# Zeroing the PSUM group-sum banks from the Vector engine in the final steps of the first two graph-convolution layers

A Trainium2 kernel in raw Bass, reviewed for correctness before it was run.

## The reference

~~~python
import numpy as np
import jax
import jax.numpy as jnp
def _softmax(x, axis=-1):
    return jax.nn.softmax(x, axis=axis)
def _gelu(x):
    return jax.nn.gelu(x, approximate=True)
def _silu(x):
    return jax.nn.silu(x)
def _sigmoid(x):
    return jax.nn.sigmoid(x)
def _layernorm(x, axis=-1, eps=1e-05):
    m = jnp.mean(x, axis=axis, keepdims=True)
    v = jnp.var(x, axis=axis, keepdims=True)
    return (x - m) / jnp.sqrt(v + eps)
def _scatter_add(tgt, idx, src, axis=0):
    return tgt.at[idx].add(src)
def _segment_sum(src, seg, n):
    return jax.ops.segment_sum(src, seg, n)
kernel_name = 'mk_gnn_resnorm_d2_gnn_r16_10d177'
def setup_inputs(seed: int=0):
    np.random.seed(seed)
    _w = jnp.asarray
    def _rec_inputs():
        import jax
        import jax.numpy as jnp
        _gk = jax.random.key(seed)
        x = -0.000202 + 1 * jax.random.normal(jax.random.fold_in(_gk, 1), (6250, 128), jnp.float32)
        _s = jax.random.randint(jax.random.fold_in(_gk, 2), (100000,), 0, 6250, jnp.int32)
        _d = jax.random.randint(jax.random.fold_in(_gk, 3), (100000,), 0, 6250, jnp.int32)
        _loop = jnp.arange(6250, dtype=jnp.int32)
        src = jnp.concatenate([_s, _d, _loop])
        dst = jnp.concatenate([_d, _s, _loop])
        _o = jnp.argsort(dst, stable=True)
        src = src[_o]
        dst = dst[_o]
        edge_type_4 = jax.random.randint(jax.random.fold_in(_gk, 12), (206250,), 0, 4, jnp.int32)
        edge_weight = jax.random.uniform(jax.random.fold_in(_gk, 13), (206250,), jnp.float32, 0.0, 0.999999)
        return (x, src, dst, edge_type_4, edge_weight)
    x, src, dst, edge_type_4, edge_weight = _rec_inputs()
    def _L0_gnn_setup():
        import jax, jax.numpy as jnp
        import numpy as np
        N_TYPES = 4
        NEG_SLOPE = 0.01
        def _conv(x, row, col, edge_type, edge_weight, W, b):
            N = x.shape[0]
            deg = jax.ops.segment_sum(jnp.ones(col.shape[0], dtype=x.dtype), col, num_segments=N)
            deg_inv_sqrt = jnp.where(deg > 0, deg ** (-0.5), jnp.zeros((), x.dtype))
            norm = deg_inv_sqrt[row] * deg_inv_sqrt[col] * edge_weight
            xw = jnp.einsum('ni,tio->tno', x, W)
            x_j = xw[edge_type, col] * norm[:, None]
            out = jax.ops.segment_sum(x_j, row, num_segments=N) + b
            return jax.nn.leaky_relu(out, negative_slope=NEG_SLOPE)
        key = jax.random.key(seed)
        ks = jax.random.split(key, 10)
        N, d, E = (3125, 128, 625000)
        x = jax.random.normal(ks[0], (N, d), dtype=jnp.float32)
        edge_index = jax.random.randint(ks[1], (2, E), 0, N, dtype=jnp.int64 if jax.config.jax_enable_x64 else jnp.int32)
        edge_type = jax.random.randint(ks[2], (E,), 0, N_TYPES)
        edge_attr = jax.random.uniform(ks[3], (E,), dtype=jnp.float32)
        bound = float(np.sqrt(6.0 / (d + d)))
        W1 = jax.random.uniform(ks[4], (N_TYPES, d, d), minval=-bound, maxval=bound, dtype=jnp.float32)
        W2 = jax.random.uniform(ks[5], (N_TYPES, d, d), minval=-bound, maxval=bound, dtype=jnp.float32)
        W3 = jax.random.uniform(ks[6], (N_TYPES, d, d), minval=-bound, maxval=bound, dtype=jnp.float32)
        b1 = jnp.zeros((d,), jnp.float32)
        b2 = jnp.zeros((d,), jnp.float32)
        b3 = jnp.zeros((d,), jnp.float32)
        return {'x': x, 'edge_index': edge_index, 'edge_type': edge_type, 'edge_attr': edge_attr, 'W1': W1, 'b1': b1, 'W2': W2, 'b2': b2, 'W3': W3, 'b3': b3}
    _L0_gnn_all = _L0_gnn_setup()
    _L0_gnn_in = {k: v for k, v in _L0_gnn_all.items() if k in ('W1', 'b1', 'W2', 'b2', 'W3', 'b3')}
    del _L0_gnn_all
    def _L1_gnn_setup():
        import jax, jax.numpy as jnp
        import numpy as np
        N_NODES = 3125
        N_EDGES = 100000
        IN_CH = 128
        OUT_CH = 64
        HEADS = 2
        NEG_SLOPE = 0.2
        key = jax.random.key(seed)
        ks = jax.random.split(key, 8)
        x = jax.random.normal(ks[0], (N_NODES, IN_CH), dtype=jnp.float32)
        edge_index = jax.random.randint(ks[1], (2, N_EDGES), 0, N_NODES, dtype=jnp.int64)
        edge_weight = jax.random.uniform(ks[2], (N_EDGES,), dtype=jnp.float32)
        W = jax.random.normal(ks[3], (IN_CH, HEADS * OUT_CH), dtype=jnp.float32) * (1.0 / np.sqrt(IN_CH))
        att_src = jax.random.normal(ks[4], (HEADS, OUT_CH), dtype=jnp.float32) * (1.0 / np.sqrt(OUT_CH))
        att_dst = jax.random.normal(ks[5], (HEADS, OUT_CH), dtype=jnp.float32) * (1.0 / np.sqrt(OUT_CH))
        bias = jnp.zeros((HEADS * OUT_CH,), dtype=jnp.float32)
        return {'x': x, 'edge_index': edge_index, 'edge_weight': edge_weight, 'W': W, 'att_src': att_src, 'att_dst': att_dst, 'bias': bias}
    _L1_gnn_all = _L1_gnn_setup()
    _L1_gnn_in = {k: v for k, v in _L1_gnn_all.items() if k in ('W', 'att_src', 'att_dst', 'bias')}
    del _L1_gnn_all
    return {'x': x, 'src': src, 'dst': dst, 'edge_type_4': edge_type_4, 'edge_weight': edge_weight, 'L0_gnn_W1': _L0_gnn_in['W1'], 'L0_gnn_b1': _L0_gnn_in['b1'], 'L0_gnn_W2': _L0_gnn_in['W2'], 'L0_gnn_b2': _L0_gnn_in['b2'], 'L0_gnn_W3': _L0_gnn_in['W3'], 'L0_gnn_b3': _L0_gnn_in['b3'], 'L1_gnn_W': _L1_gnn_in['W'], 'L1_gnn_att_src': _L1_gnn_in['att_src'], 'L1_gnn_att_dst': _L1_gnn_in['att_dst'], 'L1_gnn_bias': _L1_gnn_in['bias']}
def reference(x, src, dst, edge_type_4, edge_weight, L0_gnn_W1, L0_gnn_b1, L0_gnn_W2, L0_gnn_b2, L0_gnn_W3, L0_gnn_b3, L1_gnn_W, L1_gnn_att_src, L1_gnn_att_dst, L1_gnn_bias):
    import jax
    import jax.numpy as jnp
    def _L0_gnn_ref(x, edge_index, edge_type, edge_attr, W1, b1, W2, b2, W3, b3):
        import jax, jax.numpy as jnp
        import numpy as np
        N_TYPES = 4
        NEG_SLOPE = 0.01
        def _conv(x, row, col, edge_type, edge_weight, W, b):
            N = x.shape[0]
            deg = jax.ops.segment_sum(jnp.ones(col.shape[0], dtype=x.dtype), col, num_segments=N)
            deg_inv_sqrt = jnp.where(deg > 0, deg ** (-0.5), jnp.zeros((), x.dtype))
            norm = deg_inv_sqrt[row] * deg_inv_sqrt[col] * edge_weight
            xw = jnp.einsum('ni,tio->tno', x, W)
            x_j = xw[edge_type, col] * norm[:, None]
            out = jax.ops.segment_sum(x_j, row, num_segments=N) + b
            return jax.nn.leaky_relu(out, negative_slope=NEG_SLOPE)
        row, col = (edge_index[0], edge_index[1])
        z1 = _conv(x, row, col, edge_type, edge_attr, W1, b1)
        z2 = _conv(z1, row, col, edge_type, edge_attr, W2, b2)
        z3 = _conv(z2, row, col, edge_type, edge_attr, W3, b3)
        return (x + z1 + z2 + z3) / 4
    def _L1_gnn_ref(x, edge_index, edge_weight, W, att_src, att_dst, bias):
        import jax, jax.numpy as jnp
        import numpy as np
        N_NODES = 3125
        N_EDGES = 100000
        IN_CH = 128
        OUT_CH = 64
        HEADS = 2
        NEG_SLOPE = 0.2
        x_masked = x * (x != 0.0).astype(x.dtype)
        n = x.shape[0]
        xp = (x_masked @ W).reshape(n, HEADS, OUT_CH)
        loops = jnp.arange(n, dtype=edge_index.dtype)
        src = jnp.concatenate([edge_index[0], loops])
        dst = jnp.concatenate([edge_index[1], loops])
        a_src = jnp.einsum('nhc,hc->nh', xp, att_src)
        a_dst = jnp.einsum('nhc,hc->nh', xp, att_dst)
        alpha = jax.nn.leaky_relu(a_src[src] + a_dst[dst], NEG_SLOPE)
        m = jax.ops.segment_max(alpha, dst, num_segments=n)
        e = jnp.exp(alpha - m[dst])
        s = jax.ops.segment_sum(e, dst, num_segments=n)
        alpha = e / (s[dst] + 1e-16)
        msg = alpha[:, :, None] * xp[src]
        out = jax.ops.segment_sum(msg, dst, num_segments=n)
        return out.reshape(n, HEADS * OUT_CH) + bias
    edge_index = jnp.stack([src, dst])
    x = _layernorm(x + _L0_gnn_ref(x, edge_index, edge_type_4, edge_weight, L0_gnn_W1, L0_gnn_b1, L0_gnn_W2, L0_gnn_b2, L0_gnn_W3, L0_gnn_b3), axis=-1)
    x = _layernorm(x + _L1_gnn_ref(x, edge_index, edge_weight, L1_gnn_W, L1_gnn_att_src, L1_gnn_att_dst, L1_gnn_bias), axis=-1)
    return x
_drawn_inputs = setup_inputs
def setup_inputs(seed=0):
    import zlib
    import numpy as np
    out = dict(_drawn_inputs(seed))
    spreads = {'L0_gnn_b1': (0.0, 0.486),
     'L0_gnn_b2': (0.0, 2.0),
     'L0_gnn_b3': (0.0, 2.0),
     'L1_gnn_bias': (0.0, 0.1)}
    factors = {'edge_weight': 8.0,
     'L0_gnn_W1': 4.376,
     'L0_gnn_W2': 8.0,
     'L0_gnn_W3': 8.0,
     'L1_gnn_att_src': 3.029,
     'L1_gnn_att_dst': 4.972}
    for name, (base, spread) in spreads.items():
        noise = np.random.default_rng([zlib.crc32(name.encode()), seed]).standard_normal(out[name].shape)
        drawn = base * np.exp(spread * noise) if base else spread * noise
        out[name] = jnp.asarray(drawn.astype(out[name].dtype))
    for name, factor in factors.items():
        out[name] = (out[name] * factor).astype(out[name].dtype)
    return out
~~~

## The kernel before

This version passed the check below.

Parts that the change does not touch are left out, as marked.

~~~python
from contextlib import ExitStack
import concourse.bass as bass
from concourse import mybir
F32, BF16 = mybir.dt.float32, mybir.dt.bfloat16
I32, U32, U16 = mybir.dt.int32, mybir.dt.uint32, mybir.dt.uint16
ALU = mybir.AluOpType
ACT = mybir.ActivationFunctionType
AX = mybir.AxisListType
P = 128
N_NODES, D, N_EDGES, N_TYPES, HEADS = 6250, 128, 206250, 4, 2
HC = D // HEADS
NB = -(-N_NODES // P)
FULL, REST = N_NODES // P, N_NODES % P
PAD_NODE = NB * P
NBINS = NB + 1
COLS = -(-N_EDGES // P)
LAST_COLS = N_EDGES - (P - 1) * COLS
SPAN = 31
HIST = 26
BW = NB + 1
PARTS = 4
MARK = 1 << 13
GROUPS = [slice(g * 8, min((g + 1) * 8, SPAN)) for g in range(4)]
HALVES = [slice(0, 16), slice(16, SPAN)]
EDGES_PAD = P * COLS
BIG = 2.0 ** 100
NO_NODE = -1.0
# ... lines 28 to 37 left out
GAT = Plan(tiles=4, part=1, ring=8)
ROW = HEADS * (HC + 1) + HEADS
GAT_W = ROW + HEADS
C = 7
CHUNKS = [slice(c * C, (c + 1) * C) for c in range(NB // C)]
DIVIDED = [3, 4, 5]
DVE_LAST = 3
# ... lines 45 to 47 left out
SORT = Turns(COLS // SPAN, 4)
CH = 4
CCOLS = COLS // CH
CSPANS = SORT.steps // CH
TURN = SPAN
RING_TURNS = 3
RING = RING_TURNS * TURN
RB = 117
CSTEPS = 4 * RB
SLOT_TILES = CH * CSTEPS
GP = 4
ALL_GROUPS = SLOT_TILES // GP
GRP = Turns(ALL_GROUPS - 3, 9)
ADDS = GRP.steps + 1
DONE_FROM = (3 * CSTEPS + CCOLS) // GP
BATCHES = [range(0, 1)] + [range(n + 1, n + 1 + GP) for n in range(0, NB - 1, GP)]
NBATCH = len(BATCHES)
ROLL = 8
GAT_GROUPS = EDGES_PAD // (GAT.tiles * P)
AHEAD = BW - 2
SUBS = [(0, 7), (8, 15), (16, 23), (24, TURN - 1)]
FOURS = [range(t, min(t + 4, TURN)) for t in range(0, TURN, 4)]
assert len(FOURS) == ROLL
assert CCOLS == CSPANS * TURN and CSTEPS >= CCOLS + BW + 1 and GRP.steps % 3 == 0
assert GP * (DONE_FROM + 1) == 3 * CSTEPS + CCOLS + 1 and DONE_FROM + NBATCH < GRP.steps and NB % GP == 1
class Step:
    def __init__(self, plan, base, i=None):
        self.plan, self.base, self.i = plan, base, i
    def live(self, lag):
        return self.i is not None or 0 <= self.base + lag < self.plan.steps
    def slot(self, lag):
        return (self.base + lag) % self.plan.ring
    def at(self, lag, times=1, plus=0):
        c = (self.base + lag) * times + plus
        return c if self.i is None else self.i * (self.plan.ring * times) + c
    def landed(self, lag, earlier=0, dmas=1):
        c = 16 * dmas * ((self.base + lag) // self.plan.ring + 1 + earlier)
        return c if self.i is None else self.i * (16 * dmas) + c
def run_steps(eng, plan, behind, ahead, body, last=0):
    whole = (plan.steps - ahead - behind - last) // plan.ring
# ... lines 88 to 109 left out
def gnn_kernel(nc, x, src, dst, etype, weight, w1, b1, w2, b2, w3, b3, w_gat, att_src, att_dst,
               bias_gat, out):
    ctx = ExitStack()
    with ctx:
        def sb(name, shape, dt=F32, scope=ctx):
            return scope.enter_context(nc.sbuf_tensor(name, shape, dt))
        def sem(name):
            return ctx.enter_context(nc.semaphore(name))
        gcn_slots = nc.dram_tensor("gcn_slots", [SLOT_TILES * P, PARTS], BF16).ap()
        counted = nc.dram_tensor("counted", [P, 1], F32).ap()
        by_dst = [nc.dram_tensor(f"by_dst_{n}", [EDGES_PAD + GAT.tiles * P, 1], dt).ap()
                  for n, dt in (("src", I32), ("dst", F32))]
        gcn_tables = [nc.dram_tensor(f"gcn_table{n}", [NB * P * N_TYPES, D], F32).ap() for n in range(2)]
        gat_table = nc.dram_tensor("gat_table", [NB * P + 1, ROW], F32).ap()
# ... lines 124 to 130 left out
        ones = sb("ones", [P, P])
        zeros = sb("zeros", [P, NBINS], BF16)
        w_all = sb("w_all", [P, 3, N_TYPES * D])
        w_att = sb("w_att", [P, D])
# ... lines 135 to 253 left out
        T, R = GAT.tiles, GAT.ring
# ... lines 255 to 266 left out
        a_pair = sb("a_pair", [P, R, 2 * HEADS])
        a_drop = sb("a_drop", [P, R, HEADS])
        a_scale = sb("a_scale", [P, R, HEADS])
        a_z = sb("a_z", [P, R, T, HEADS])
        a_l = sb("a_l", [P, R, T, HEADS])
        state = sb("state", [P, NB, 3, HEADS])
        bank = [ctx.enter_context(nc.psum_tensor(f"bank{k}", [P, 512], F32)) for k in range(4)]
        wide = ctx.enter_context(nc.psum_tensor("wide", [P, 2, HEADS, T, P], F32))
        bank += [wide[:, k // 2, k % 2, :, :].rearrange("p t e -> p (t e)") for k in range(4)]
        s_const, s_fill, s_chain = sem("s_const"), sem("s_fill"), sem("s_chain")
        s_in = {n: sem(f"s_in_{n}") for n in ("src", "dst", "type", "weight", "x", "w", "bias", "next")}
        s_pads, s_dst, s_pair, s_paired = sem("s_pads"), sem("s_dst"), sem("s_pair"), sem("s_paired")
        s_plan, s_planned = sem("s_plan"), sem("s_planned")
        s_vals = sem("s_vals")
        s_wide = sem("s_wide")
        s_keys, s_total, s_upto, s_first, s_field = (sem(n) for n in ("s_keys", "s_total", "s_upto", "s_first", "s_field"))
        s_at, s_at2 = sem("s_at"), sem("s_at2")
        s_lower, s_ranked, s_picked, s_pos, s_pos2 = (sem(n) for n in ("s_lower", "s_ranked", "s_picked", "s_pos", "s_pos2"))
        s_val2, s_pv, s_packed, s_sums = sem("s_val2"), sem("s_pv"), sem("s_packed"), sem("s_sums")
        s_turned, s_run, s_wrote = sem("s_turned"), sem("s_run"), sem("s_wrote")
        s_key, s_fewer, s_node = sem("s_key"), sem("s_fewer"), sem("s_node")
        s_count, s_counted, s_list = sem("s_count"), sem("s_counted"), sem("s_list")
        s_tile, s_sel, s_flip = [sem(f"s_tile{c}") for c in range(CH)], sem("s_sel"), sem("s_flip")
        s_idx, s_rec = sem("s_idx"), sem("s_rec")
        s_idx0, s_flip0, s_field0, s_quarter = sem("s_idx0"), sem("s_flip0"), sem("s_field0"), sem("s_quarter")
        s_tiled, s_starts = sem("s_tiled"), sem("s_starts")
        s_gen, s_gend, s_gst, s_gsc = (sem(n) for n in ("s_gen", "s_gend", "s_gst", "s_gsc"))
        s_hot, s_cnt = sem("s_hot"), sem("s_cnt")
        s_sqrt = sem("s_sqrt")
        s_g = [sem(f"s_g{k}") for k in range(len(FOURS))]
        s_land, s_copied, s_ghot, s_gpe, s_gadd = (sem(n) for n in ("s_land", "s_copied", "s_ghot", "s_gpe", "s_gadd"))
        s_z = [sem(f"s_z{l}") for l in range(4)]
        s_tT = sem("s_tT")
        s_tc = sem("s_tc")
        s_tm = sem("s_tm")
        s_tr = sem("s_tr")
        s_tw = [sem(f"s_tw{k}") for k in range(4)]
        s_ln, s_ln2 = sem("s_ln"), sem("s_ln2")
        s_row = sem("s_row")
        s_third, s_added = sem("s_third"), sem("s_added")
        s_den, s_divided = sem("s_den"), sem("s_divided")
        s_one = sem("s_one")
        s_gtw = sem("s_gtw")
        s_el = [sem(f"s_el{k}") for k in range(R)]
        sa = {n: sem(f"sa_{n}") for n in ("lo", "miss", "cand", "T", "hotT", "scale", "node", "p", "msg",
                                          "pv", "add", "max", "m1", "m2", "m3", "m4", "m5", "e1", "e2",
                                          "e3", "pair")}
        s_ag = [sem(f"s_ag{k}") for k in range(R)]
        s_src = sem("s_src")
        s_apart = sem("s_apart")
        s_fin, s_last, s_out = sem("s_fin"), sem("s_last"), sem("s_out")
        step_col = bank[2][0:RB, 0:CH * 4]
        begun_blocks = wide[0:65, :, :, :, :].rearrange("p a h t e -> p (a h) (t e)")[:, :, 0:CSTEPS]
        iota_ps = bank[0][:, 0:P]
        p_ps = bank[3][:, 0:GAT.ring * GAT.tiles * HEADS].rearrange("p (r t h) -> p r t h", r=GAT.ring, t=GAT.tiles)
        def node_ps(j):
            return bank[2 - j % 2][:, 256:256 + GAT.tiles * 2 * HEADS]
        def pv_ps(j):
            return bank[1 + j % 2][:, 0:HEADS * (HC + 1)]
        acc_v = acc[:, :, 0:HEADS * (HC + 1)].rearrange("p b (h c) -> p b h c", h=HEADS)
        def sums_of(j):
            return bank[(2, 3, 5)[j % 3]]
        def spread(ap, shape):
            return ap.to_broadcast(shape)
        def product_bank(b):
            return bank[(1, 6, 7)[b % 3]][:, :]
        def turned(n):
            width = len(BATCHES[n])
            return nodeT[:, 0:width, :].rearrange("p b e -> p (b e)"), bank[4][:, 0:width * P]
        def turns(layer, n):
            return NB + (layer - 1) * NBATCH + n
        def plane_bank(c, n):
            return bank[(3 * c + n) % 8]
        def of_block(q, lag):
            return q.i is not None or 0 <= q.base + lag < NB
        block = ctx.enter_context(nc.Block())
        def tw_before(layer, k):
            return layer * len(range(k, NB, 4))
        @block.sync
        def _(sp):
            def load_edges(name, dram, tile):
                flat = dram.rearrange("(o n) -> o n", o=1)
                for low, high in ((0, P - 16), (P - 16, P - 1)):
                    part = flat[0:1, low * COLS:high * COLS].rearrange("o (p c) -> (o p) c", p=high - low)
                    sp.dma_start(tile[low:high, :], part).then_inc(s_in[name], 16)
                sp.dma_start(tile[P - 1:P, 0:LAST_COLS], flat[0:1, (P - 1) * COLS:]).then_inc(s_in[name], 16)
            sp.wait_ge(s_fill, 4)
            load_edges("dst", dst, dst_i)
            load_edges("src", src, src_i)
            load_edges("type", etype, type_i)
            load_edges("weight", weight, w_f)
            sp.wait_ge(s_fill, 5)
            sp.dma_start(xs[:, 0:FULL, :],
                         x[0:FULL * P, :].rearrange("(b p) f -> p b f", p=P)).then_inc(s_in["x"], 16)
            sp.dma_start(xs[0:REST, FULL, :], x[FULL * P:, :]).then_inc(s_in["x"], 16)
            for l, w in enumerate((w1, w2, w3)):
                sp.dma_start(w_all[:, l, :].rearrange("i (t o) -> i t o", t=N_TYPES),
                             w.rearrange("t i o -> i t o")).then_inc(s_in["w"], 16)
            sp.dma_start(w_att[:, :], w_gat).then_inc(s_in["w"], 16)
            for l, b in enumerate((b1, b2, b3, bias_gat)):
                sp.dma_start(bias[:, l, :], b.partition_broadcast(P)).then_inc(s_in["bias"], 16)
            for l, a in enumerate((att_src, att_dst)):
# ... lines 369 to 371 left out
            sp.dma_start(dst_next[0:P - 1, :],
                         dst[COLS:].rearrange("(n o) -> n o", o=1)[0:(P - 2) * COLS + 1:COLS, :],
                         allow_slow_non_contiguous=True).then_inc(s_in["next"], 16)
            for n in range(2):
                sp.dma_start(by_dst[n][EDGES_PAD:, 0].rearrange("(p t) -> p t", p=P), pads[n][:, :]
# ... lines 377 to 444 left out
        def _(pool):
            nc.gpsimd.iota(iota[:, :], [[1, P]], base=0, channel_multiplier=0,
                           allow_small_or_imprecise_dtypes=True)
            nc.gpsimd.iota(iota_b[:, :], [[1, P]], base=0, channel_multiplier=0,
                           allow_small_or_imprecise_dtypes=True)
            nc.gpsimd.memset(ones[:, :], 1.0).then_inc(s_const, 1)
            pool.wait_ge(s_const, 1)
# ... lines 452 to 455 left out
            nc.gpsimd.iota(iota_n[:, :], [[1, CSTEPS]], base=0, channel_multiplier=0,
                           allow_small_or_imprecise_dtypes=True)
            nc.gpsimd.iota(step_no[:, :], [[0, CH], [RB, 4]], base=1, channel_multiplier=1,
                           allow_small_or_imprecise_dtypes=True)
            nc.gpsimd.iota(bin_at[:, :], [[CSTEPS, CH]], base=0, channel_multiplier=1,
                           allow_small_or_imprecise_dtypes=True)
            nc.gpsimd.iota(bin_no[:, :], [[0, 1]], base=0, channel_multiplier=1,
                           allow_small_or_imprecise_dtypes=True)
            nc.gpsimd.memset(nothing[:, :], 0.0).then_inc(s_const, 1)
            def body(q):
                if not q.live(0):
                    return
                k = q.slot(0)
# ... lines 469 to 477 left out
            def place_all(first_op, key, cols, starts_at):
# ... lines 479 to 482 left out
                def done(ins, i=None):
# ... lines 484 to 486 left out
                    count = first_op + n
                    wait_apart(pool, s_gen, count if i is None else i * loop_ops + count, s_apart)
                done(nc.gpsimd.memset(place[:, cols], 0.0))
                done(nc.gpsimd.memset(base[:, 0:1], 0.0))
                done(nc.gpsimd.memset(base[:, 1:2], 0.0))
                before_loop = n
                with pool.Fori(0, BW) as i:
                    if starts_at is not None:
                        done(nc.gpsimd.tensor_copy(base[:, 0:1], starts_at[:, bass.ds(i, 1)]), i)
                    done(nc.gpsimd.tensor_scalar(mine[:, 0:width], key, base[:, 1:2], None, ALU.is_equal), i)
# ... lines 497 to 504 left out
                    pool.dma_start(counted[:, :], got[:, width - 1:width],
                                   allow_slow_non_contiguous=True).then_inc(s_gend, 16)
                    wait_apart(pool, s_gend, i * 32 + (16 + s_gend_from[0]), s_apart)
                    pool.dma_start(others[:, 0, :], counted.rearrange("p o -> (p o)").partition_broadcast(P)
# ... lines 509 to 520 left out
                    done(nc.gpsimd.tensor_tensor(place[:, cols], place[:, cols], got[:, :], ALU.add), i)
                    if starts_at is None:
                        done(nc.gpsimd.tensor_tensor(base[:, 0:1], base[:, 0:1], others[:, 0, 0:1], ALU.add), i)
                    done(nc.gpsimd.tensor_scalar(base[:, 1:2], base[:, 1:2], 1.0, None, ALU.add), i)
# ... lines 525 to 581 left out
            for layer in range(3):
                for k in range(4):
                    pool.wait_ge(s_tw[k], 16 * (layer + 1) * len(range(k, NB, 4)))
                if layer:
                    pool.wait_ge(s_copied, layer * GRP.steps)
                for q in range(SORT.steps):
                    c, u = divmod(q, CSPANS)
                    if q == 0 and not layer:
                        pool.wait_ge(s_idx0, 1)
                    if (q == 1 or c and u == 0) and not layer:
                        pool.wait_ge(s_idx, c + 1)
                    for low, high in SUBS:
# ... lines 594 to 597 left out
                        if q >= RING_TURNS:
                            wait_apart(pool, s_copied, layer * GRP.steps - (-steps // GP), s_apart)
                        for t in range(low, high + 1):
                            tile = TURN * q + t
# ... lines 602 to 631 left out
        def _(act):
# ... lines 633 to 711 left out
            def scale_rows(layer):
# ... lines 713 to 751 left out
                def scale(q, values):
                    j = q.slot(0) % 3
                    *slots, tile = values
                    if q.live(-3) or layer:
                        act.wait_ge(s_gpe, q.at(-3, 1, GRP.steps * layer + 1))
                    act.wait_ge(s_land, tile + (CH * CCOLS * layer + 1))
                    for k in range(GP):
# ... lines 759 to 761 left out
                    last.then_inc(s_copied, 1)
                run_steps(act, GRP, 3, 0, body, NBATCH + 1)
            for layer in range(3):
                scale_rows(layer)
# ... lines 766 to 812 left out
        def _(pe):
            pe.wait_ge(s_const, 2)
            pe.wait_ge(s_hot, 1)
            nc.tensor.matmul(bank[1][:, 256:256 + BW], lo_hot[:, 0, 0, :], zeros[:, 0:BW],
                             start=True, stop=False).then_inc(s_cnt, 1)
            with pe.Fori(0, COLS // (2 * HIST)) as i:
                for h in range(2):
                    pe.wait_ge(s_hot, i * 2 + h + 1)
                    for c in range(HIST):
                        last = nc.tensor.matmul(bank[1][:, 256:256 + BW], lo_hot[:, h, c, :],
                                                hi_hot[:, h, c, :], start=False, stop=False,
)
                    last.then_inc(s_cnt, 1)
            nc.tensor.matmul(bank[1][:, 256:256 + BW], lo_hot[:, 0, 0, :], zeros[:, 0:BW],
                             start=False, stop=True).then_inc(s_cnt, 1)
            pe.wait_ge(s_plan, 1)
            nc.tensor.matmul(bank[1][:, 64:64 + NB], ones[:, :], deg_f[:, :], start=True, stop=True
                             ).then_inc(s_planned, 1)
            def count_sources():
                pe.wait_ge(s_count, 1)
                for c in range(CH):
                    last = nc.tensor.matmul(bank[6][0:BW, c:c + 1], src_count[:, c, :], ones[:, 0:1],
                                            start=True, stop=True)
                last.then_inc(s_counted, 1)
            def start_blocks():
                pe.wait_ge(s_count, 2)
                nc.tensor.matmul(bank[7][0:BW, 0:CH], before[0:BW, 0:BW], block_n[:, :], start=True, stop=True
                                 ).then_inc(s_counted, 1)
            def start_groups():
                pe.wait_ge(s_plan, 2)
                nc.tensor.matmul(bank[0][0:NB, 500:501], bins[0:1, 7, 0:NB], ones[0:1, 0:1],
                                 start=True, stop=True).then_inc(s_planned, 1)
            def pass_groups():
                pe.wait_ge(s_plan, 3)
                nc.tensor.matmul(bank[0][:, 0:GAT.groups], ones[0:NB, :], passed[:, 0, :], start=True, stop=True)
                nc.tensor.matmul(bank[1][0:1, 0:GAT.groups], ones[0:NB, 0:1], passed[:, 1, :],
                                 start=True, stop=True).then_inc(s_planned, 1)
            def list_steps(numbers):
                for n in numbers:
                    c, k = divmod(n, 4)
                    last = nc.tensor.matmul(step_col[:, n:n + 1], ended[:, c, k * RB:(k + 1) * RB], ones[0:NB, 0:1],
                                            start=True, stop=True)
                return last
            def list_starts():
                nc.tensor.matmul(bank[2][:, 64:64 + CH * BW], ones[0:BW, :],
                                 start_diag[:, :, :].rearrange("p c b -> p (c b)"), start=True, stop=True
                                 ).then_inc(s_counted, 1)
            def list_begun():
                for c in range(CH):
                    last = nc.tensor.matmul(begun_blocks[:, c, :], ones[0:NB, 0:65], ended[:, c, :],
                                            start=True, stop=True)
                last.then_inc(s_counted, 1)
            count_sources()
# ... lines 866 to 869 left out
            def total(c, w, k):
                return nc.tensor.matmul(bank[6][0:BW, w * 64 + c:w * 64 + c + 1], hot[:, k, c, :],
                                        ones_b[:, 0:1], start=True, stop=True)
            def body(q):
                if q.live(3):
# ... lines 875 to 882 left out
                if q.live(2):
                    pe.wait_ge(s_first, q.at(2, 1, 1))
                    for g, cs in enumerate(GROUPS):
# ... lines 886 to 889 left out
                        nc.tensor.matmul(flat, before_b[:, :],
                                         hot[:, q.slot(2), cs, :].rearrange("p c b -> p (c b)"),
                                         start=True, stop=False)
                        for i, c in enumerate(range(cs.start, cs.stop)):
                            last = nc.tensor.matmul(bank[g][:, i * BW:(i + 1) * BW],
                                                    starts[:, q.slot(2) % 2, c:c + 1].to_broadcast([BW, P]),
                                                    ident_b[0:BW, 0:BW], start=False,
                                                    stop=(c == cs.stop - 1))
                        last.then_inc(s_lower, 1)
                if q.live(-1):
# ... lines 900 to 902 left out
                    for n in range(PARTS):
                        last = nc.tensor.matmul(bank[7][0:BW, n * P:(n + 1) * P],
                                                packed[:, n * BW:(n + 1) * BW], ident_b[:, :],
                                                start=True, stop=True)
                    last.then_inc(s_turned, 1)
                if q.live(0):
# ... lines 909 to 921 left out
                if of_block(q, -1):
# ... lines 923 to 925 left out
                    nc.tensor.matmul(bank[5][:, :], nodeT[:, q.slot(-1) % 2, :], w_all[:, 0, :],
                                     start=True, stop=True).then_inc(s_tm, 1)
            run_steps(pe, SORT, 5, 3, body)
            pe.wait_ge(s_ranked, len(GROUPS) * SORT.steps)
# ... lines 930 to 933 left out
            pe.wait_ge(s_count, 4)
            nc.tensor.matmul(bank[3][0:1, 0:1], falls[:, 3:4], ones[:, 0:1], start=True, stop=True
                             ).then_inc(s_counted, 1)
            list_steps(range(8, 4 * CH))
            list_starts()
            pe.wait_ge(s_run, SORT.steps)
            pe.wait_ge(s_field0, 1)
            nc.tensor.matmul(bank[3][:, 0:TURN], field[:, 0, 0, 0:P], first_sel[:, :], start=True, stop=True
                             ).then_inc(s_flip0, 1)
            list_begun()
# ... lines 944 to 966 left out
            def sum_gcn(layer):
# ... lines 968 to 975 left out
                def products(n):
                    pe.wait_ge(s_tc, turns(layer + 1, n) + 1)
                    if layer == 2 and n == 0:
                        pe.wait_ge(s_row, 1)
                    weights = w_all[:, layer + 1, :] if layer < 2 else w_row[:, :]
                    for i, b in enumerate(BATCHES[n]):
                        if b >= 3:
                            pe.wait_ge(s_tr, (layer + 1) * NB + b - 2)
                        nc.tensor.matmul(product_bank(b)[:, 0:weights.shape[1]], nodeT[:, i, :], weights,
                                         start=True, stop=True).then_inc(s_tm, 1)
                def body(q):
                    if not q.live(0):
                        return
                    n = q.base - DONE_FROM if q.i is None else -1
                    if n == NBATCH and layer < 2:
                        products(n - 1)
                    add_up(q, ahead.pop() if n >= 1 else places_of(q))
                    if 0 <= n < NBATCH:
                        if n >= 1 and layer < 2:
                            products(n - 1)
                        ahead.append(places_of(Step(GRP, q.base + 1)))
                        if layer < 2:
                            turn(n)
                    if layer == 2 and n >= 1:
                        turn(n - 1)
                        products(n - 1)
                def places_of(q):
                    _, places = nc.values_load_multi_w_load_instructions(
                        gcn_at[64:65, bass.ds(q.at(0), 1), 0:GP].rearrange("p g k -> p (g k)"),
                        engines=(mybir.EngineType.PE,), min_val=0, max_val=(GP - 1) * D,
                        skip_runtime_bounds_check_because="a block less its group's first, at most one per step")
                    return places
                def add_up(q, places):
                    j = q.slot(0)
                    if q.live(-3) or layer:
                        pe.wait_ge(s_gadd, q.at(-3, 1, ADDS * layer + 2))
                    nc.tensor.matmul(sums_of(j)[:, :], zeros[0:1, 0:1].to_broadcast([1, P]),
                                     zeros[0:1, 0:1].to_broadcast([1, GP * D]), start=True, stop=False)
                    pe.wait_ge(s_ghot, q.at(0, 1, GRP.steps * layer + 1))
                    pe.wait_ge(s_copied, q.at(0, 1, GRP.steps * layer + 1))
                    for k in range(GP):
                        last = nc.tensor.matmul(sums_of(j)[:, bass.ds(places[k], D)], g_hot[:, j % 3, k, :],
                                                g_step[:, j % 3, k, :], start=False, stop=(k == GP - 1))
                    last.then_inc(s_gpe, 1)
                run_steps(pe, GRP, 3, 0, body, NBATCH + 1)
            pe.wait_ge(s_idx, CH)
            pe.wait_ge(s_rec, 2 * CH)
            for layer in range(3):
                sum_gcn(layer)
            def body(q):
                if q.live(3):
                    j, w = q.slot(3), q.slot(3) % 2
                    pe.wait_ge(sa["cand"], q.at(3, 1, 1))
                    if q.live(1):
                        pe.wait_ge(sa["hotT"], q.at(1, 1, 1))
                    for h in range(HEADS):
                        for t in range(T):
                            last = nc.tensor.transpose(wide[:, w, h, t, :], a_cand[:, w, h, t, :],
                                                       ident[:, :])
                    last.then_inc(sa["T"], 1)
                if q.live(-1):
                    pe.wait_ge(sa["msg"], q.at(-1, 1, 1))
                    if q.live(-3):
                        pe.wait_ge(sa["add"], q.at(-3, 1, 2))
                    j = q.slot(-1)
                    for t in range(T):
                        last = nc.tensor.matmul(pv_ps(j), a_hot[:, j, t, :],
                                                a_msg[:, j % 2, t, :], start=(t == 0), stop=(t == T - 1))
                    last.then_inc(sa["pv"], 1)
                if q.live(2):
# ... lines 1046 to 1048 left out
                    for t in range(T):
                        last = nc.tensor.matmul(node_ps(j)[:, t * 4:(t + 1) * 4], a_hotT[:, j % 2, t, :],
                                                a_pair[:, j, :], start=True, stop=True)
                    last.then_inc(sa["node"], 1)
            run_steps(pe, GAT, 2, 5, body)
        @block.vector
        def _(dve):
            V = nc.vector
# ... lines 1057 to 1064 left out
            V.memset(dst_next[:, :], PAD_NODE).then_inc(s_fill, 1)
            V.memset(zeros[:, :], 0.0).then_inc(s_fill, 1)
            def pairs(ap, shape):
                return spread(ap.unsqueeze(2), shape)
# ... lines 1069 to 1113 left out
            chain(V.memset(bins[:, 0, NB:], float(EDGES_PAD - N_EDGES)))
            chain(V.tensor_tensor_scan(bins[:, 3, :], total, zeros[:, 0:NBINS], 0.0,
                                       ALU.add, ALU.add))
            chain(V.tensor_tensor(bins[:, 4, :], bins[:, 3, :], total, ALU.subtract))
# ... lines 1118 to 1170 left out
            def body(q):
# ... lines 1172 to 1191 left out
                if q.live(3):
# ... lines 1193 to 1195 left out
                    one_hot(hot[:, k3, :, :], src_hi[:, span, :], iota_b).then_inc(s_keys, 1)
                if q.i is None and q.base == -3:
                    plan_groups()
                    code_weights()
                if q.i is None and q.base == -2:
                    code_rest()
                if q.i is None and q.base == -1:
                    code_sources()
                if q.live(0):
# ... lines 1205 to 1222 left out
                if q.live(3):
                    dve.wait_ge(s_total, q.at(3, 1, 1))
                    ps = bank[6][0:BW, w3 * 64:w3 * 64 + SPAN]
                    if q.live(1):
                        dve.wait_ge(s_first, q.at(1, 1, 1))
                        dve.wait_ge(s_at, q.at(1, 2, 3))
                    V.tensor_tensor_scan(upto[:, w3, :], ps, zeros[0:BW, 0:SPAN], 0.0, ALU.add, ALU.add
                                         ).then_inc(s_upto, 1)
                if q.live(1):
# ... lines 1232 to 1380 left out
            def layer_gcn(layer):
# ... lines 1382 to 1384 left out
                def hot(q):
                    if q.live(2):
                        j = q.slot(2) % 3
                        if q.live(-1) or layer:
                            dve.wait_ge(s_gpe, q.at(-1, 1, GRP.steps * layer + 1))
                        lo = rec_lo[:, bass.ds(q.at(2, GP), GP)]
                        V.tensor_tensor(g_hot[:, j, :, :], spread(iota_ps.unsqueeze(1), [P, GP, P]),
                                        spread(lo.unsqueeze(2), [P, GP, P]), ALU.is_equal).then_inc(s_ghot, 1)
                def body(q):
                    n = q.base - DONE_FROM if q.i is None else -1
                    if layer < 2 or not 0 <= n < NBATCH:
                        hot(q)
                    if q.live(0):
                        j = q.slot(0)
                        if j % 3 == 0:
                            blocks[:] = blocks_of(gcn_at[0:1, bass.ds(q.at(0), 3), 0])
                        dve.wait_ge(s_gpe, q.at(0, 1, GRP.steps * layer + 1))
                        dst_ap = acc_all[:, bass.ds(blocks[j % 3], GP), 0:D]
                        dve.wait_ge(s_gadd, q.at(0, 1, adds + 1))
                        V.tensor_tensor(dst_ap, dst_ap, sums_of(j).rearrange("p (k d) -> p k d", k=GP), ALU.add
                                        ).then_inc(s_gadd, 1)
                        if layer == 2 and 1 <= n <= NBATCH:
                            masked(n - 1)
                        if 0 <= n < NBATCH:
                            dve.wait_ge(s_gadd, q.at(0, 1, adds + 2))
                            next_z(layer, slice(BATCHES[n].start, BATCHES[n].stop))
                            if layer < 2:
                                dve.wait_ge(s_tT, turns(layer + 1, n) + 1)
                                V.tensor_copy(*turned(n)).then_inc(s_tc, 1)
                                if n == NBATCH - 1:
                                    chain(V.scalar_tensor_tensor(xs[:, :, :], xs[:, :, :], 1.0 if layer else 5.0,
                                                                 z[:, :, :], ALU.mult, ALU.add))
                            else:
                                ln_stats(BATCHES[n], 16.0 * 1e-5)
                                hot(q)
                                third(n)
                run_steps(dve, GRP, 3, 2, body, NBATCH + 1)
                dve.wait_ge(s_gadd, adds + ADDS)
            def next_z(layer, bs):
                shape = [P, bs.stop - bs.start, D]
                chain(V.tensor_tensor(z[:, bs, :], acc[:, bs, 0:D],
                                      spread(inv_deg[:, bs].unsqueeze(2), shape), ALU.mult))
                chain(V.tensor_tensor(z[:, bs, :], z[:, bs, :],
                                      spread(bias[:, layer, :].unsqueeze(1), shape), ALU.add))
                chain(V.scalar_tensor_tensor(z[:, bs, :], z[:, bs, :], 0.01, z[:, bs, :],
                                             ALU.mult, ALU.max))
                if layer < 2:
                    dve.sem_inc(s_z[layer + 1], shape[1])
                else:
                    chain(V.tensor_tensor(xs[:, bs, :], xs[:, bs, :], z[:, bs, :], ALU.add))
            def ln_stats(blocks, eps):
                for b in blocks:
                    last = V.bn_stats(stats[:, b, :], xs[:, b, :])
                chain(last)
                for b in blocks:
                    last = V.bn_aggr(mv[:, b, :], stats[:, b, :])
                chain(last)
                var = mv[:, blocks.start:blocks.stop, 1]
                chain(V.tensor_scalar(var, var, eps, None, ALU.add))
                dve.sem_inc(s_ln, 1)
            def masked(n):
                bs = slice(BATCHES[n].start, BATCHES[n].stop)
                dve.wait_ge(s_added, n + 1)
                chain(V.scalar_tensor_tensor(z[:, bs, :], xs[:, bs, :], 0.0, xs[:, bs, :],
                                             ALU.not_equal, ALU.mult))
                dve.sem_inc(s_z[3], len(BATCHES[n]))
            def third(n):
# ... lines 1452 to 1468 left out
            def body(q):
# ... lines 1470 to 1524 left out
                if q.live(2):
                    dve.wait_ge(sa["m4"], q.at(2, 1, 1))
                    V.tensor_scalar(top, a_top[:, m, :].unsqueeze(1), 1.0, None, ALU.mult
                                    ).then_inc(sa["m5"], 1)
                if q.i is None and q.base == GAT.steps:
                    dve.wait_ge(sa["add"], q.at(-2, 1, 1))
                    quotients(slice(0, NB - C))
# ... lines 1532 to 1590 left out
_INS = ["x", "src", "dst", "edge_type_4", "edge_weight", "L0_gnn_W1", "L0_gnn_b1", "L0_gnn_W2",
        "L0_gnn_b2", "L0_gnn_W3", "L0_gnn_b3", "L1_gnn_W", "L1_gnn_att_src", "L1_gnn_att_dst",
        "L1_gnn_bias"]
def kernel(**inputs):
# ... lines 1595 to 1597 left out
    from concourse.bass_utils import run_bass_kernel_spmd as _run
    nc = _bacc.Bacc("TRN2", target_bir_lowering=False, num_devices=1)
    arrays, args = {}, []
    for name in _INS:
        a = _np.ascontiguousarray(inputs[name])
        arrays[f"in_{name}"] = a
        args.append(nc.dram_tensor(f"in_{name}", a.shape, _mybir.dt.from_np(a.dtype),
                                   kind="ExternalInput").ap())
    out = nc.dram_tensor("out_x", (N_NODES, D), F32, kind="ExternalOutput").ap()
# ... lines 1607 to 1610 left out
~~~

## The change

Each step of the graph-convolution sum starts with a zero matmul that clears a whole PSUM bank before four one-hot matmuls add into it. In the tail of layers 0 and 1 the Tensor engine also carries the transposes and the next layer's products, so the change moves this clear to the Vector engine. After the Vector engine has added a bank into `acc`, it sets the bank to zero for the step three later and counts this on a new semaphore `s_clear`. The Tensor engine waits for that count and accumulates straight onto the zeros.

~~~diff
--- before.py
+++ after.py
@@ -293,8 +293,9 @@
         s_gen, s_gend, s_gst, s_gsc = (sem(n) for n in ("s_gen", "s_gend", "s_gst", "s_gsc"))
         s_hot, s_cnt = sem("s_hot"), sem("s_cnt")
         s_sqrt = sem("s_sqrt")
         s_g = [sem(f"s_g{k}") for k in range(len(FOURS))]
+        s_clear = sem("s_clear")
         s_land, s_copied, s_ghot, s_gpe, s_gadd = (sem(n) for n in ("s_land", "s_copied", "s_ghot", "s_gpe", "s_gadd"))
         s_z = [sem(f"s_z{l}") for l in range(4)]
         s_tT = sem("s_tT")
         s_tc = sem("s_tc")
@@ -334,8 +335,10 @@
             width = len(BATCHES[n])
             return nodeT[:, 0:width, :].rearrange("p b e -> p (b e)"), bank[4][:, 0:width * P]
         def turns(layer, n):
             return NB + (layer - 1) * NBATCH + n
+        def cleared(layer, q, lag):
+            return layer < 2 and q.i is None and DONE_FROM <= q.base + lag < GRP.steps
         def plane_bank(c, n):
             return bank[(3 * c + n) % 8]
         def of_block(q, lag):
             return q.i is not None or 0 <= q.base + lag < NB
@@ -1006,12 +1009,15 @@
                         skip_runtime_bounds_check_because="a block less its group's first, at most one per step")
                     return places
                 def add_up(q, places):
                     j = q.slot(0)
-                    if q.live(-3) or layer:
+                    if cleared(layer, q, 0):
+                        pe.wait_ge(s_clear, (GRP.steps - DONE_FROM) * layer + q.base - DONE_FROM + 1)
+                    elif q.live(-3) or layer:
                         pe.wait_ge(s_gadd, q.at(-3, 1, ADDS * layer + 2))
-                    nc.tensor.matmul(sums_of(j)[:, :], zeros[0:1, 0:1].to_broadcast([1, P]),
-                                     zeros[0:1, 0:1].to_broadcast([1, GP * D]), start=True, stop=False)
+                    if not cleared(layer, q, 0):
+                        nc.tensor.matmul(sums_of(j)[:, :], zeros[0:1, 0:1].to_broadcast([1, P]),
+                                         zeros[0:1, 0:1].to_broadcast([1, GP * D]), start=True, stop=False)
                     pe.wait_ge(s_ghot, q.at(0, 1, GRP.steps * layer + 1))
                     pe.wait_ge(s_copied, q.at(0, 1, GRP.steps * layer + 1))
                     for k in range(GP):
                         last = nc.tensor.matmul(sums_of(j)[:, bass.ds(places[k], D)], g_hot[:, j % 3, k, :],
@@ -1417,8 +1423,10 @@
                             else:
                                 ln_stats(BATCHES[n], 16.0 * 1e-5)
                                 hot(q)
                                 third(n)
+                        if cleared(layer, q, 3):
+                            V.memset(sums_of(j)[:, :], 0.0).then_inc(s_clear, 1)
                 run_steps(dve, GRP, 3, 2, body, NBATCH + 1)
                 dve.wait_ge(s_gadd, adds + ADDS)
             def next_z(layer, bs):
                 shape = [P, bs.stop - bs.start, D]
~~~

## The check

The check is the build for the chip, then a run in the instruction-level simulator with its race detector on. The run must end, and the outputs must be finite and agree with the reference within bounds. The ways it can end:

A. it passes
B. a data race: two accesses to the same memory (SBUF, PSUM or DRAM) that nothing orders, a PSUM bank conflict among them
C. a semaphore race: a wait that different increments can meet, or an increment or clear that is not ordered with a wait and can change what the wait sees
D. deadlock or hang: instructions wait on each other for ever, whether the build finds the cycle, the simulator stops, or the run times out
E. NaN or inf turns up in an output or on the way
F. wrong values: finite, but they differ from the reference by more than the check allows
G. a read of memory that was never written or still holds another tile's data, or an access out of bounds
H. the build refuses the kernel: no space, an operand or instruction that the hardware rules do not allow, or a check of the builder such as low-precision accumulation
I. the chip stops the program with an error

## The review, before the run

**Which steps are affected.** The constants give `COLS` = 1612, `CCOLS` = 403, `CSTEPS` = 468, `GRP.steps` = 465, `DONE_FROM` = 451, `NBATCH` = 13. `cleared(layer, q, 0)` holds on PE for bases 451..464. `cleared(layer, q, 3)` holds on DVE for bases 448..461. Both need `q.i is None`.

The DVE call is `run_steps(dve, GRP, 3, 2, body, NBATCH + 1)`, so `whole` = (465-2-3-14)//9 = 49. The loop covers 441 steps. If it begins at base 3, as the arguments suggest, the unrolled tail begins at 444, before 448. PE also gets 49 and 444, before 451. The body of `run_steps` is not shown, but the existing `n` logic already depends on this tail.

**Counts of `s_clear`.** DVE base b-3 makes increment b-451+1, 14 per layer. PE waits for `(GRP.steps - DONE_FROM) * layer + q.base - DONE_FROM + 1`: 1..14 in layer 0, 15..28 in layer 1. These match one for one. Only DVE increments the semaphore. Layer 2 takes the old path on both sides.

**Same bank.** The ring is 9, so step b and step b+3 share `j % 3`. `sums_of(j)` on DVE is the bank that PE uses three steps later.

**PE against DVE on the bank.** DVE waits `s_gpe` for step q before its add, so PE's writes of step q precede both the add and the memset. PE's next write to that bank is step q+3, behind `s_clear`. The memset follows the add in DVE order, so dropping the `s_gadd` wait loses nothing. At the next layer, step 0 again waits on `s_gadd` and issues a start matmul.

**Other users of banks 2, 3 and 5.** In this tail, transposes use bank 4, products use 1, 6 and 7, and the iota copy is in bank 0. No visible line touches the sum banks.

**Written-bits.** The Trainium skill's "PSUM — Partial Sum Buffer" page says Vector writes leave the bits alone, and that a zero seed is right whether the next matmul adds or overwrites. Earlier steps' full-width start matmuls left the bits set. Columns that no matmul touches hold the memset's zeros, so DVE's 512-column read sees defined data. The memset is fp32, a 4-byte dtype, as that page asks of Vector writes to PSUM.

**Deadlock.** The memset for step p is at DVE step p-3. `hot` for step p is issued at DVE step p-2, and PE already waits for it through `s_ghot`. The new wait is therefore implied by an old one. DVE's `s_tT` wait at base p-3 is met by `turn` at PE step p-3, earlier in PE's program.

**Group flags.** The matmuls now run with `start=False` after an earlier `stop=True`. The same page says stop has no effect on the chip. A simulator that insists on an open group would object, but nothing shown says it does.

**Least trusted place.** At DVE bases 448, 449 and 450, `n` is negative, so `dve.wait_ge(s_gadd, q.at(0, 1, adds + 2))` does not run. The memset directly follows the `tensor_tensor` that reads the same bank. From 451 on, that wait stands between them.

This is a write after a read on one engine. The add consumes its inputs before the later instruction can write, and the engine is an in-order queue. The Trainium skill's "VectorE: DVE Perf Modes" page reports stale data only for read-after-write. A detector that demands a semaphore for every same-engine conflict would flag these three steps in each of the two layers. That is the main remaining risk.

**Others.** One more semaphore brings the visible total to about 142, of the 256 on the core, of which some are reserved. DVE's later read of the bank passes through PE and `s_gpe`. Rounding is unchanged, because the seed is still exactly zero.

Chances: A 0.75, B 0.12, C 0.02, D 0.02, E 0.01, F 0.03, G 0.01, H 0.02, I 0.02.

Forecast: A

## The result

The version failed with a data race.

~~~text
RaceCondition: Single-core race (core 0)
WRITE(bank3) without proper synchronization with prior op READ(bank3) which is DVE instruction #1980, but this WRITE is only synchronized with DVE instructions through #1978.
Prior Instruction I-46980 : DVE TensorTensor out=[dt.float32@acc_set:R[DVE_tmp_46985][[6968, 128], [134, 4], [1, 128]]] in=[dt.float32@acc_set:R[DVE_tmp_46985][[6968, 128], [134, 4], [1, 128]], dt.float32@bank3_set:[[512, 128], [1, 512]]] op=AluOpType.add  update:S[s_gadd]++1
Current Instruction I-46987 : DVE Memset out=[dt.float32@bank3_set:[[512, 128], [1, 512]]] mode=Const constant=0  update:S[s_clear]++1
~~~

## The repair

A later version passed the same check. Against the failing version:

~~~diff
--- before.py
+++ after.py
@@ -1013,21 +1013,24 @@
                     if cleared(layer, q, 0):
                         pe.wait_ge(s_clear, (GRP.steps - DONE_FROM) * layer + q.base - DONE_FROM + 1)
                     elif q.live(-3) or layer:
                         pe.wait_ge(s_gadd, q.at(-3, 1, ADDS * layer + 2))
                     if not cleared(layer, q, 0):
                         nc.tensor.matmul(sums_of(j)[:, :], zeros[0:1, 0:1].to_broadcast([1, P]),
                                          zeros[0:1, 0:1].to_broadcast([1, GP * D]), start=True, stop=False)
                     pe.wait_ge(s_ghot, q.at(0, 1, GRP.steps * layer + 1))
                     pe.wait_ge(s_copied, q.at(0, 1, GRP.steps * layer + 1))
+                    opens = cleared(layer, q, 0)
                     for k in range(GP):
-                        last = nc.tensor.matmul(sums_of(j)[:, bass.ds(places[k], D)], g_hot[:, j % 3, k, :],
-                                                g_step[:, j % 3, k, :], start=False, stop=(k == GP - 1))
+                        place = slice(0, D) if opens and k == 0 else bass.ds(places[k], D)
+                        last = nc.tensor.matmul(sums_of(j)[:, place], g_hot[:, j % 3, k, :],
+                                                g_step[:, j % 3, k, :], start=opens and k == 0,
+                                                stop=(k == GP - 1))
                     last.then_inc(s_gpe, 1)
                 run_steps(pe, GRP, 3, 0, body, NBATCH + 1)
             pe.wait_ge(s_idx, CH)
             pe.wait_ge(s_rec, 2 * CH)
             for layer in range(3):
                 sum_gcn(layer)
             def body(q):
                 if q.live(3):
                     j, w = q.slot(3), q.slot(3) % 2
@@ -1419,18 +1422,19 @@
                                 V.tensor_copy(*turned(n)).then_inc(s_tc, 1)
                                 if n == NBATCH - 1:
                                     chain(V.scalar_tensor_tensor(xs[:, :, :], xs[:, :, :], 1.0 if layer else 5.0,
                                                                  z[:, :, :], ALU.mult, ALU.add))
                             else:
                                 ln_stats(BATCHES[n], 16.0 * 1e-5)
                                 hot(q)
                                 third(n)
                         if cleared(layer, q, 3):
+                            dve.wait_ge(s_gadd, q.at(0, 1, adds + 2))
                             V.memset(sums_of(j)[:, :], 0.0).then_inc(s_clear, 1)
                 run_steps(dve, GRP, 3, 2, body, NBATCH + 1)
                 dve.wait_ge(s_gadd, adds + ADDS)
             def next_z(layer, bs):
                 shape = [P, bs.stop - bs.start, D]
                 chain(V.tensor_tensor(z[:, bs, :], acc[:, bs, 0:D],
                                       spread(inv_deg[:, bs].unsqueeze(2), shape), ALU.mult))
                 chain(V.tensor_tensor(z[:, bs, :], z[:, bs, :],
                                       spread(bias[:, layer, :].unsqueeze(1), shape), ALU.add))
~~~

## Which parts matter

Each of these was run through the same check:

- only the part of the repair at lines 1022 to 1024 (from `for k in range(GP):`) of the failing version: failed with a data race, as before

## Why

**The fault.** The added lines in the Vector engine's body are `if cleared(layer, q, 3):` and `V.memset(sums_of(j)[:, :], 0.0).then_inc(s_clear, 1)`. The memset overwrites the bank that the add a few lines above reads through `sums_of(j).rearrange("p (k d) -> p k d", k=GP)`. The add increments `s_gadd` when it completes. The memset can be issued without any wait on that increment.

**When the wait is missing.** `cleared(layer, q, 3)` holds for bases 448 to 461, since `DONE_FROM` is 451 and `GRP.steps` is 465. The only later wait on `s_gadd` in the body is `dve.wait_ge(s_gadd, q.at(0, 1, adds + 2))`, under `if 0 <= n < NBATCH:`. There `n` is base - 451, so bases 451 to 461 pass through it and 448, 449 and 450 do not.

At those three bases the latest wait on the engine's own work is `dve.wait_ge(s_gadd, q.at(0, 1, adds + 1))`. It covers the adds up to the previous step, not the current one.

**The message.** Base 448 has slot 448 % 9 = 7, and 7 % 3 = 1, so `sums_of(j)` is `bank[3]`. It is also the first of the added memsets in program order, and the tool names bank3. The prior instruction is the TensorTensor that increments `s_gadd`. The current one is the Memset that increments `s_clear`.

The tool says the memset is ordered with DVE only through #1978, while the read is #1980. Between two adds the visible body issues one other DVE operation, the compare in `hot`. That fits #1978 as the add of 447, #1979 as the compare and #1980 as the add of 448. The layer is not printed.

**What the change lost.** Before it, the Tensor engine made the clear of step p behind `pe.wait_ge(s_gadd, q.at(-3, 1, ADDS * layer + 2))`. For p = 451 that is count 450 plus the layer's offset, the completion of add 448. The change replaced this wait by one on `s_clear` and moved the clear to an engine that, at bases 448 to 450, did not wait for the same count.

**The repair.** The line that removes the race is `dve.wait_ge(s_gadd, q.at(0, 1, adds + 2))` directly before the memset. At base 448 it asks for `adds + 450`. Each layer's count starts with one increment beyond its steps, and steps 0 to 448 add 449 more, so this is reached exactly when add 448 has completed. It is a real completion wait, so it orders the two accesses and does not merely hide them. From base 451 on it repeats a wait that has already been met.

The part on the Tensor engine (`start=opens and k == 0` and the fixed place `slice(0, D)`) concerns the written-bits and how the accumulation group opens. It orders nothing between the add and the memset. The run with only the part at lines 1022 to 1024 again failed with a data race, which agrees.

**Not settled.** The wait alone was not run. Whether the simulator, once past the race, would also have objected to matmuls with `start=False` after a memset is therefore open. By the Trainium skill's page "PSUM — Partial Sum Buffer", a zero seed is safe whether the bit is set or clear, so the values should not need that part.

## On a chip

Nothing shown settles whether a chip would be harmed. The Trainium skill's page "VectorE: DVE Perf Modes" measures stale results for a read after a write on this engine, not for a write after a read, but it also says that a following instruction which is not held may start before the earlier one has finished. If the memset did overtake the add's reads, part of a group sum would enter `acc` as zero.

## The review in hindsight

The review found the exact place and chose another letter. It named bases 448, 449 and 450, said that `dve.wait_ge(s_gadd, q.at(0, 1, adds + 2))` does not run there, and called this "the main remaining risk", yet gave B only 0.12.

The step that went wrong is "The memset follows the add in DVE order, so dropping the `s_gadd` wait loses nothing", later defended with "The add consumes its inputs before the later instruction can write". Issue order was taken for completion order. The page it cited measures one hazard and is silent on the other, and that silence was read as safety.

The code pointed the other way. The old wait on the Tensor engine tied the clear to completion of the add through `s_gadd`, and after the change no line did so at 448 to 450. The Vector code already waits on its own semaphore before the add itself, with `dve.wait_ge(s_gadd, q.at(0, 1, adds + 1))`, so at that place the code did not rely on program order within that engine. The check's own wording, two accesses that nothing orders, makes no exception for one engine.

The arithmetic of `s_clear`, the bank mapping and the argument on the written-bits are not contradicted by any run.

## What to carry to other kernels

When an operation moves from one engine to another, list each wait that stood before it and find its equal on the new engine; being later in the same queue did not count as order for this race detector, even for a write after a read. Where a wait sits inside a condition, compare the condition's range with the range of the new operation: here 451 to 463 against 448 to 461 left three steps bare. A conflict that has been found and has no wait should weigh heavily in a forecast for a check with a race detector.
